# A change to a kernel

A Trainium2 kernel in Tile for eight cores. Each change is traced through the code before it is run; then its result is given, and at the end why.

## The inputs

From the reference program:

~~~python
kernel_name = 'mk_conv_attn_hybrid_d2_conv_nchw512_r4_289ad9'
~~~

The reference program's inputs, by name, type and shape, before any split over the cores:

~~~text
x: bfloat16 [16, 128, 16, 16]
L0_conv_Wq: bfloat16 [16, 128]
L0_conv_bq: bfloat16 [16]
L0_conv_Wk: bfloat16 [16, 128]
L0_conv_bk: bfloat16 [16]
L0_conv_Wv: bfloat16 [128, 128]
L0_conv_bv: bfloat16 [128]
L0_conv_gamma: bfloat16 [1]
L1_attn_Wq: bfloat16 [128, 128]
L1_attn_Wk: bfloat16 [128, 128]
L1_attn_Wv: bfloat16 [128, 128]
L1_attn_Wo: bfloat16 [128, 128]
L1_ffn_router_w: bfloat16 [128, 8]
L1_ffn_router_b: bfloat16 [8]
L1_ffn_w1: bfloat16 [8, 128, 256]
L1_ffn_b1: bfloat16 [8, 256]
L1_ffn_wg: bfloat16 [8, 256, 256]
L1_ffn_bg: bfloat16 [8, 256]
L1_ffn_wv: bfloat16 [8, 256, 256]
L1_ffn_bv: bfloat16 [8, 256]
L1_ffn_w2: bfloat16 [8, 256, 128]
L1_ffn_b2: bfloat16 [8, 128]
~~~

## The kernel

This version passes the check below.

~~~python
import ml_dtypes
import numpy as np
from concourse import mybir
AXES = ("core_a", "core_b", "hbm")
F32 = mybir.dt.float32
F16 = mybir.dt.float16
BF16 = mybir.dt.bfloat16
ACT = mybir.ActivationFunctionType
ALU = mybir.AluOpType
AX = mybir.AxisListType
def input_shard_spec():
    s = {"x": (AXES, None, None, None)}
    for n in ("w1", "wg", "wv"):
        s["L1_ffn_" + n] = (AXES, None, None)
    for n in ("b1", "bg", "bv"):
        s["L1_ffn_" + n] = (AXES, None)
    return s
def _constants():
    eye = np.eye(128, dtype=np.float32)
    idx = np.arange(128)
    blk = (idx[:, None] // 4 == idx[None, :] // 4).astype(np.float32) * 0.25
    small = np.zeros((128, 4), np.float32)
    small[:, 1] = 1e-5
    small[:, 2] = (idx % 32 == 16).astype(np.float32)
    small[:, 3] = -0.5
    c32 = np.concatenate([blk, small], axis=1)
    dT = eye.copy()
    dT[127, :] = -1.0
    dT[:, 127] = 0.0
    e127 = np.zeros((128, 128), np.float32)
    e127[0, 127] = 1.0
    cbf = np.concatenate([eye, dT, e127], axis=1).astype(ml_dtypes.bfloat16)
    return c32, cbf, eye.astype(np.float16), eye
def kernel(tc, ins, outs):
    nc = tc.nc
    out = outs[0]
    groups = [list(range(8))]
    c32d, cbfd, cfhd, cidd = (nc.inline_tensor(a, name=n) for a, n in zip(_constants(), ("c32d", "cbfd", "cfhd", "cidd")))
    ET = mybir.EngineType
    with (
        tc.manual_schedule(engines={ET.PE, ET.DVE, ET.Activation, ET.Pool}),
        tc.sbuf_pool(name="const", bufs=1) as cp,
        tc.sbuf_pool(name="work", bufs=1) as wp,
        tc.sbuf_pool(name="rot", bufs=3) as rp,
        tc.psum_pool(name="pr", bufs=2) as prp,
        tc.psum_pool(name="pl", bufs=1) as plp,
        tc.psum_pool(name="pm", bufs=1) as pmp,
        tc.psum_pool(name="pe", bufs=2) as pep,
        tc.psum_pool(name="ps", bufs=2) as psp,
    ):
        def bank(pool, name):
            return lambda shape, dt=F32: pool.tile(shape, dt, name=name, tag=name)
        pr, pl, pm, pe, ps = bank(prp, "pr"), bank(plp, "pl"), bank(pmp, "pm"), bank(pep, "pe"), bank(psp, "ps")
        mm = nc.tensor.matmul
        x = cp.tile([128, 2, 256], BF16, name="x")
        c32 = cp.tile([128, 132], F32, name="c32")
        idf_ = cp.tile([128, 128], F32, name="idf")
        cbf = cp.tile([128, 3, 128], BF16, name="cbf")
        idh = cp.tile([128, 128], F16, name="idh")
        l0w = cp.tile([128, 2, 128], BF16, name="l0w")
        l0T = cp.tile([128, 2, 4, 32], BF16, name="l0T")
        lkT = cp.tile([128, 16], BF16, name="lkT")
        cols = cp.tile([128, 2], BF16, name="cols")
        bkb = cp.tile([128, 16], BF16, name="bkb")
        bvb = cp.tile([128, 128], BF16, name="bvb")
        brow = cp.tile([128, 768], BF16, name="brow")
        rbb = cp.tile([128, 8], BF16, name="rbb")
        aw = cp.tile([128, 4, 128], BF16, name="aw")
        w1 = cp.tile([128, 256], BF16, name="w1")
        wgv = cp.tile([128, 2, 2, 256], BF16, name="wgv")
        rw = cp.tile([128, 8], BF16, name="rw")
        b2 = cp.tile([128, 128], BF16, name="b2")
        w2 = cp.tile([128, 8, 2, 128], BF16, name="w2")
        B1, BG = 0, 256
        blk, idf = c32[:, 0:128], idf_[:]
        zeps, eps, kone, mhalf = c32[:, 128:130], c32[:, 129:130], c32[:, 130:131], c32[:, 131:132]
        idb, dT, e127 = cbf[:, 0], cbf[:, 1], cbf[:, 2]
        V_, A_, G_, T_ = nc.vector, nc.scalar, nc.gpsimd, nc.tensor
        kT = wp.tile([128, 4, 4, 32], F16, name="kT")
        wqk = cp.tile([128, 2, 8, 32], BF16, name="wqk")
        wvo = cp.tile([128, 2, 128], BF16, name="wvo")
        Kms = [wp.tile([128, 2, 4, 256], F16, name=f"Km{b}") for b in range(2)]
        V = wp.tile([128, 4, 8, 17], F16, name="V")
        nms = [[wp.tile([128, 2, 4, 32], F16, name=f"nm{b}{g}") for g in range(2)] for b in range(2)]
        gts = [wp.tile([128, 256], F16, name=f"gt{b}") for b in range(2)]
        colf = cp.tile([128, 2], F32, name="colf")
        rwf = wp.tile([128, 8], F32, name="rwf")
        ones = wp.tile([128, 128], BF16, name="ones")
        A_.preload_act_table_set("natural_log_exp_and_others")
        nc.sync.dma_start(out=x[:], in_=ins["x"].rearrange("b c h w -> c b (h w)"))
        A_.dma_start(out=c32[:], in_=c32d[:, :])
        V_.memset(l0w[:, 1], 0.0)
        V_.memset(l0T[:, 1], 0.0)
        V_.memset(brow[:], 0.0)
        V_.memset(kT[:], 0.0)
        V_.memset(wqk[:], 0.0)
        V_.memset(Kms[0][:], 0.0)
        G_.memset(cols[:], 0.0)
        nc.sync.dma_start(out=cbf[:], in_=cbfd[:, :].rearrange("p (a c) -> p a c", a=3))
        A_.dma_start(out=l0w[:, 0, :], in_=ins["L0_conv_Wv"][:, :])
        nc.sync.dma_start(out=l0w[0:16, 1, :], in_=ins["L0_conv_Wk"][:, :])
        A_.dma_start(out=l0w[32:48, 1, :], in_=ins["L0_conv_Wq"][:, :])
        nc.sync.dma_start(out=idh[:], in_=cfhd[:, :])
        G_.dma_start(out=bkb[:], in_=ins["L0_conv_bk"][:].unsqueeze(0).to_broadcast([128, 16]))
        G_.dma_start(out=bvb[:], in_=ins["L0_conv_bv"][:].unsqueeze(0).to_broadcast([128, 128]))
        for r in (0, 32, 64):
            G_.dma_start(out=cols[r:r + 16, 0:1], in_=ins["L0_conv_bq"][:].unsqueeze(1))
        G_.dma_start(out=cols[:, 1:2], in_=ins["L0_conv_gamma"][:].unsqueeze(0).to_broadcast([128, 1]))
        for i, n in enumerate(("Wq", "Wk", "Wv", "Wo")):
            nc.sync.dma_start(out=aw[:, i, :], in_=ins["L1_attn_" + n][:, :])
        nc.sync.dma_start(out=w1[:], in_=ins["L1_ffn_w1"].rearrange("e c h -> c (e h)"))
        nc.sync.dma_start(out=brow[0:1, B1:B1 + 256], in_=ins["L1_ffn_b1"][:, :])
        nc.sync.dma_start(out=wgv[:, :, 0], in_=ins["L1_ffn_wg"].rearrange("e (k p) f -> p (e k) f", p=128))
        nc.sync.dma_start(out=wgv[:, :, 1], in_=ins["L1_ffn_wv"].rearrange("e (k p) f -> p (e k) f", p=128))
        nc.sync.dma_start(out=brow[0:1, BG:BG + 256], in_=ins["L1_ffn_bg"][:, :])
        nc.sync.dma_start(out=brow[0:1, BG + 256:BG + 512], in_=ins["L1_ffn_bv"][:, :])
        nc.sync.dma_start(out=rw[:], in_=ins["L1_ffn_router_w"][:, :])
        nc.sync.dma_start(out=rbb[:], in_=ins["L1_ffn_router_b"][:].unsqueeze(0).to_broadcast([128, 8]))
        nc.sync.dma_start(out=idf_[:], in_=cidd[:, :])
        nc.sync.dma_start(out=w2[:], in_=ins["L1_ffn_w2"].rearrange("e (k p) d -> p e k d", p=128))
        Rs = [pr([128, 2, 128]) for _ in range(2)]
        xt = x[:].rearrange("p b (t n) -> p (b t) n", n=128)
        xn = wp.tile([128, 2, 256], F16, name="xn")
        xlo = wp.tile([128, 2, 256], F16, name="xlo")
        x32 = wp.tile([128, 2, 256], F32, name="x32")
        xnt = xn[:].rearrange("p b (t n) -> p (b t) n", n=128)
        xlot = xlo[:].rearrange("p b (t n) -> p (b t) n", n=128)
        mvs, gss, grss, gps = [], [], [], []
        sts = [wp.tile([128, 6], F32, name=f"st{b}") for b in range(2)]
        mvs = [wp.tile([128, 2], F32, name=f"mv{b}") for b in range(2)]
        gss = [wp.tile([128, 3], F32, name=f"gs{b}") for b in range(2)]
        grss = [wp.tile([128, 1], F32, name=f"grs{b}") for b in range(2)]
        for b in range(2):
            V_.bn_stats(sts[b][:], x[:, b])
        for b in range(2):
            V_.bn_aggr(mvs[b][:], sts[b][:])
        for b in range(2):
            V_.scalar_tensor_tensor(mvs[b][:, 1:2], mvs[b][:, 0:1], mvs[b][:, 0:1], mvs[b][:, 1:2], op0=ALU.mult, op1=ALU.add)
        for t in range(4):
            mm(Rs[t // 2][:, t % 2], xt[:, t], idb, start=(t % 2 == 0), stop=False, skip_group_check=True)
        for b in range(2):
            gps.append((pm if b == 0 else pl)([128, 2]))
            mm(gps[b][:], blk, mvs[b][:], start=True, stop=True)
        l0p = pe([128, 2, 128], BF16)
        for i in range(2):
            T_.transpose(l0p[:, i], l0w[:, i], idb)
        lnvs = [wp.tile([128, 1], F32, name=f"glnv{b}") for b in range(2)]
        for b in range(2):
            V_.tensor_tensor(gss[b][:, 0:2], gps[b][:], zeps, op=ALU.add)
            V_.scalar_tensor_tensor(gss[b][:, 2:3], gss[b][:, 0:1], gss[b][:, 0:1], gss[b][:, 1:2], op0=ALU.mult, op1=ALU.subtract)
            A_.activation(lnvs[b][:], gss[b][:, 2:3], ACT.Ln, scale=-1.0)
            A_.activation(grss[b][:], lnvs[b][:], ACT.Exp, scale=-0.5)
        def gn_apply(eng, dst, b):
            eng.tensor_scalar(dst, x[:, b], gss[b][:, 0:1], grss[b][:, 0:1], op0=ALU.subtract, op1=ALU.mult)
        gn_apply(V_, xn[:, 0], 0)
        V_.tensor_copy(lkT[:], l0p[:, 1, 0:16])
        V_.tensor_copy(l0T[:, 1, 0:3, 0:16], l0p[:, 1, 32:48].unsqueeze(1).to_broadcast([128, 3, 16]))
        A_.copy(l0T[:, 0].rearrange("p r d -> p (r d)"), l0p[:, 0])
        gn_apply(V_, xn[:, 1], 1)
        gn_apply(G_, x32[:, 1], 1)
        G_.tensor_tensor(xlo[:, 1], x32[:, 1], xn[:, 1], op=ALU.subtract)
        G_.memset(V[:], 1.0)
        for g in range(2):
            G_.memset(nms[0][g][:], 0.0)
        G_.memset(ones[:], 1.0)
        G_.tensor_copy(rwf[:], rw[:])
        G_.memset(b2[:], 0.0)
        G_.memset(Kms[1][:], 0.0)
        nc.sync.dma_start(out=b2[0:8, :], in_=ins["L1_ffn_b2"][:, :])
        vT = wp.tile([128, 4, 128], F16, name="vT")
        q = wp.tile([128, 4, 128], F16, name="q")
        vkT = wp.tile([128, 2, 128], F16, name="vkT")
        qb = [q[:, 2 * b:2 * b + 2].rearrange("p a b -> p (a b)") for b in range(2)]
        tt = [range(2 * b, 2 * b + 2) for b in range(2)]
        kps, vps, qps, vkps = [], [], [], []
        def l0_kv(b):
            kp = pm([128, 2, 16])
            vp = ps([128, 2, 128])
            for t in tt[b]:
                mm(kp[:, t - 2 * b], xnt[:, t], lkT[:], start=True, stop=True)
            for t in tt[b]:
                mm(vp[:, t - 2 * b], xnt[:, t], l0T[:, 0].rearrange("p r d -> p (r d)"), start=True, stop=True)
            V_.tensor_tensor(
                kT[:, 2 * b:2 * b + 2, 0:3, 0:16],
                kp[:].unsqueeze(2).to_broadcast([128, 2, 3, 16]),
                bkb[:].unsqueeze(1).unsqueeze(1).to_broadcast([128, 2, 3, 16]), op=ALU.add)
            A_.copy(vT[:, 2 * b:2 * b + 2], vp[:])
        def l0_q(b):
            qp = pe([128, 256])
            mm(qp[:], l0T[:, 1].rearrange("p r d -> p (r d)"), xn[:, b], start=True, stop=True)
            A_.activation(qb[b], qp[:], ACT.Identity, bias=colf[:, 0:1])
            qps.append(qp)
        def l0_qlo(b):
            V_.scalar_tensor_tensor(qb[b][32:64], qps[b][32:64], colf[32:64, 0:1], qb[b][32:64], op0=ALU.add, op1=ALU.subtract)
        def l0_vk(b):
            vkp = ps([128, 128])
            for t in tt[b]:
                mm(vkp[:], kT[:, t].rearrange("p r d -> p (r d)"), bvb[:], start=(t == 2 * b), stop=False)
            for t in tt[b]:
                mm(vkp[:], kT[:, t].rearrange("p r d -> p (r d)"), vT[:, t], start=False, stop=(t == 2 * b + 1))
            vkps.append(vkp)
        def l0_vkT(b):
            V_.tensor_scalar(vkT[:, b], vkps[b][:], colf[:, 1:2], None, op0=ALU.mult)
            V_.scalar_tensor_tensor(vkT[64:96, b], vkps[b][64:96], colf[64:96, 1:2], vkT[64:96, b], op0=ALU.mult, op1=ALU.subtract)
        def l0_add(b, src, last=False):
            for t in tt[b]:
                mm(Rs[b][:, t % 2], src[:, t], vkT[:, b] if last else idh[:], start=False, stop=last, skip_group_check=True)
        l0_kv(0)
        A_.copy(colf[:], cols[:])
        l0_q(0)
        gn_apply(V_, x32[:, 0], 0)
        l0_kv(1)
        l0_vk(0)
        V_.tensor_tensor(xlo[:, 0], x32[:, 0], xn[:, 0], op=ALU.subtract)
        l0_q(1)
        l0_add(0, xnt)
        l0_add(1, xnt)
        l0_qlo(0)
        l0_vkT(0)
        l0_add(0, xlot)
        l0_add(0, q, True)
        l0_vk(1)
        def stats(src, name):
            mvt = wp.tile([128, 2, 2], F32, name=f"{name}mv")
            bss = [wp.tile([128, 6], F32, name=f"{name}bs{i}") for i in range(2)]
            for i in range(2):
                V_.bn_stats(bss[i][:], src[:, i])
            for i in range(2):
                V_.bn_aggr(mvt[:, i], bss[i][:])
            return mvt
        def rstd(mvt, name, pw=False):
            rs = wp.tile([128, 2], F32, name=f"{name}rs")
            t = wp.tile([128, 2], F32, name=f"{name}ve")
            if pw:
                V_.tensor_scalar(t[:], mvt[:, :, 1], 1e-5, None, op0=ALU.add)
                G_.tensor_tensor(rs[:], t[:], mhalf.to_broadcast([128, 2]), op=ALU.pow)
            else:
                A_.activation(t[:], mvt[:, :, 1], ACT.Ln, bias=eps)
                A_.activation(rs[:], t[:], ACT.Exp, scale=-0.5)
            return rs
        def scale(src, mvt, rs, name):
            xl = wp.tile([128, 2, 128], F16, name=f"{name}xl")
            for i in range(2):
                V_.tensor_scalar(xl[:, i], src[:, i], mvt[:, i, 0:1], rs[:, i:i + 1], op0=ALU.subtract, op1=ALU.mult)
            return xl
        def flip(xl, pool, eng, name):
            tp = pool([128, 2, 128], F16)
            for i in range(2):
                T_.transpose(tp[:, i], xl[:, i], idh[:])
            a = wp.tile([128, 256], F16, name=name)
            (eng.copy if eng is A_ else eng.tensor_copy)(a[:], tp[:].rearrange("p t n -> p (t n)"))
            return a
        l0_qlo(1)
        l0_vkT(1)
        m0 = stats(Rs[0], "a0")
        r0 = rstd(m0, "a0")
        l0_add(1, xlot)
        l0_add(1, q, True)
        awp = pl([128, 4, 128], BF16)
        for i in range(4):
            T_.transpose(awp[:, i], aw[:, i], idb)
        awv = awp[:].rearrange("p i (h d) -> p i h d", d=16)
        A_.mul(wqk[:, 0, :, 0:16], awv[:, 0], 0.25)
        A_.copy(wqk[:, 1, :, 0:16], awv[:, 1])
        m1 = stats(Rs[1], "a1")
        r1 = rstd(m1, "a1")
        A_.copy(wvo[:], awp[:, 2:4])
        mp = pl([128, 2, 128])
        for k in range(2):
            mm(mp[:, k], brow[:, B1 + 128 * k:B1 + 128 * k + 128], e127, start=(k == 0), stop=False, skip_group_check=True)
            mm(mp[:, k], w1[:, 128 * k:128 * k + 128], dT, start=False, stop=(k == 1), skip_group_check=True)
        w1m = wp.tile([128, 2, 128], F16, name="w1m")
        aa = []
        xl0 = scale(Rs[0], m0, r0, "a0")
        aa.append(flip(xl0, pm, A_, "at0"))
        xl1 = scale(Rs[1], m1, r1, "a1")
        Qs = [wp.tile([128, 2, 256], F16, name=f"Q{b}") for b in range(2)]
        Ks = [wp.tile([128, 2, 256], F16, name=f"K{b}") for b in range(2)]
        def project(b, g, w, pool):
            p = pool([128, 256])
            mm(p[:], wqk[:, w, 4 * g:4 * g + 4].rearrange("p h d -> p (h d)"), aa[b][:], start=True, stop=True)
            return p
        def key_rows(eng, b, g):
            for j in range(4):
                sl = slice(32 * j, 32 * j + 32)
                eng.tensor_copy(Kms[b][sl, g, j], Ks[b][sl, g])
        def values(b):
            vp = pm([128, 2, 8, 16])
            for i in range(2):
                mm(vp[:, i].rearrange("p h d -> p (h d)"), aa[b][:, 128 * i:128 * i + 128], wvo[:, 0], start=True, stop=True)
            A_.copy(V[:, 2 * b:2 * b + 2, :, 0:16].rearrange("p t h d -> p (t h) d"), vp[:].rearrange("p t h d -> p (t h) d"))
        def qk_act(b, g, pool):
            qp = project(b, g, 0, pe)
            kp = project(b, g, 1, pool)
            A_.copy(Qs[b][:, g], qp[:])
            A_.activation(Ks[b][:, g], kp[:], ACT.Identity, bias=kone)
            key_rows(G_, b, g)
        qp = project(0, 0, 0, pe)
        kp = project(0, 0, 1, ps)
        A_.copy(Qs[0][:, 0], qp[:])
        V_.tensor_scalar(Ks[0][:, 0], kp[:], kone, None, op0=ALU.add)
        key_rows(V_, 0, 0)
        aa.append(flip(xl1, pm, A_, "at1"))
        qk_act(0, 1, ps)
        values(0)
        A_.copy(w1m[:], mp[:])
        units = [(b, g, j) for b in range(2) for g in range(2) for j in range(4)]
        ss, sts2, pts, q2s, ops = {}, {}, {}, {}, {}
        def S(u):
            if u >= 16:
                return
            b, g, j = units[u]
            s = ss[u] = ps([128, 2, 256])
            for qt in range(2):
                mm(s[:, qt], Qs[b][:, g, 128 * qt:128 * qt + 128], Kms[b][:, g, j], start=True, stop=True)
        def MAX(u):
            b, g, j = units[u]
            V_.tensor_reduce(nms[b][g][:, :, j, 16], ss[u][:], axis=AX.X, op=ALU.max, negate=True)
        def Q2(G):
            b, g = divmod(G, 2)
            q2p = pm([128, 256])
            mm(q2p[:], wqk[:, 0, 4 * g:4 * g + 4].rearrange("p h d -> p (h d)"), aa[b][:], start=True, stop=False, skip_group_check=True)
            for qt in range(2):
                mm(q2p[:, 128 * qt:128 * qt + 128], nms[b][g][:, qt].rearrange("p h d -> p (h d)"), idh[:], start=False, stop=(qt == 1), skip_group_check=True)
            q2s[G] = rp.tile([128, 256], F16, name="q2")
            A_.copy(q2s[G][:], q2p[:])
        def E(u):
            b, g, j = units[u]
            s = pe([128, 2, 256])
            for kt in range(2):
                mm(s[:, kt], Kms[b][:, g, j, 128 * kt:128 * kt + 128], q2s[u // 4][:], start=True, stop=True)
            pts[u] = rp.tile([128, 2, 256], F16, name="pt", bufs=6)
            A_.activation(pts[u][:], s[:], ACT.Exp)
        def PV(u):
            b, g, j = units[u]
            if u % 8 == 0:
                ops[b] = pl([128, 2, 8, 17])
            h = 4 * g + j
            for qt in range(2):
                for kt in range(2):
                    mm(ops[b][:, qt, h], pts[u][:, kt, 128 * qt:128 * qt + 128], V[:, 2 * b + kt, h], start=(kt == 0), stop=(kt == 1))
        ons, ots = {}, {}
        def normalise(b):
            rl = rp.tile([128, 2, 8, 1], F32, name="rl")
            V_.reciprocal(rl[:], ops[b][:, :, :, 16:17])
            ons[b] = rp.tile([128, 2, 8, 16], F16, name="on")
            V_.tensor_tensor(ons[b][:], ops[b][:, :, :, 0:16], rl[:].to_broadcast([128, 2, 8, 16]), op=ALU.mult)
        def attn_flip(b, eng):
            otp = pm([128, 2, 128], F16)
            for qt in range(2):
                T_.transpose(otp[:, qt], ons[b][:, qt].rearrange("p h d -> p (h d)"), idh[:])
            ots[b] = rp.tile([128, 2, 128], F16, name="ot")
            (eng.copy if eng is A_ else eng.tensor_copy)(ots[b][:], otp[:])
        def attn_add(b):
            for qt in range(2):
                mm(Rs[b][:, qt], ots[b][:, qt], wvo[:, 1], start=False, stop=True, skip_group_check=True)
        xrs = [wp.tile([128, 2, 128], F32, name=f"xr{b}") for b in range(2)]
        xfs = [wp.tile([128, 2, 128], F32, name=f"xf{b}") for b in range(2)]
        t2s = [wp.tile([128, 2, 128], F16, name=f"t2{b}") for b in range(2)]
        scs = [wp.tile([128, 2, 8], F32, name=f"sc{b}") for b in range(2)]
        tops = [wp.tile([128, 2, 8], F32, name=f"top{b}") for b in range(2)]
        exs = [wp.tile([128, 2, 8], F32, name=f"ex{b}") for b in range(2)]
        msks = [wp.tile([128, 2, 8], F32, name=f"msk{b}") for b in range(2)]
        ds = [wp.tile([128, 2, 8], F32, name=f"d{b}") for b in range(2)]
        zs = [wp.tile([128, 2, 1], F32, name=f"z{b}") for b in range(2)]
        Gs = [wp.tile([128, 2, 8], F16, name=f"G{b}") for b in range(2)]
        dgs = [wp.tile([128, 4, 2, 2, 128], F16, name=f"dg{b}") for b in range(2)]
        th = wp.tile([128, 2, 8], F32, name="th")
        om = wp.tile([128, 2, 8], F32, name="om")
        trs, us, mts, rts, xhs, xTs = {}, {}, {}, {}, {}, {}
        def copy(eng, dst, src):
            (eng.copy if eng is A_ else eng.tensor_copy)(dst, src)
        def r_raw(b, eng):
            copy(eng, xrs[b][:], Rs[b][:])
            trs[b] = pm([128, 2, 128])
            for i in range(2):
                T_.transpose(trs[b][:, i], xrs[b][:, i], idf)
            G_.tensor_copy(t2s[b][:], xrs[b][:])
        def r_dot(b, eng):
            copy(eng, xfs[b][:], trs[b][:])
            us[b] = pm([128, 2, 8])
            for i in range(2):
                mm(us[b][:, i], xfs[b][:, i], rwf[:], start=True, stop=True)
        def r_score(b):
            for i in range(2):
                V_.scalar_tensor_tensor(scs[b][:, i], nsum[:], mts[b][:, i, 0:1], us[b][:, i], op0=ALU.mult, op1=ALU.add)
            for i in range(2):
                V_.scalar_tensor_tensor(scs[b][:, i], scs[b][:, i], rts[b][:, i:i + 1], rbb[:], op0=ALU.mult, op1=ALU.add)
            for i in range(2):
                V_.max(tops[b][:, i], scs[b][:, i])
            V_.tensor_tensor(ds[b][:], scs[b][:], tops[b][:, :, 0:1].to_broadcast([128, 2, 8]), op=ALU.subtract)
            V_.tensor_tensor(msks[b][:], scs[b][:], tops[b][:, :, 1:2].to_broadcast([128, 2, 8]), op=ALU.is_ge)
        def r_gate(b):
            V_.reduce_sum(zs[b][:], exs[b][:], axis=AX.X)
            V_.reciprocal(zs[b][:], zs[b][:])
            for i in range(2):
                V_.scalar_tensor_tensor(Gs[b][:, i], exs[b][:, i], zs[b][:, i], msks[b][:, i], op0=ALU.mult, op1=ALU.mult)
        def r_diag(b, e2):
            G_.tensor_tensor(
                dgs[b][:, e2],
                idh[:].unsqueeze(1).unsqueeze(1).to_broadcast([128, 2, 2, 128]),
                Gs[b][:, :, 2 * e2:2 * e2 + 2].unsqueeze(3).to_broadcast([128, 2, 2, 128]),
                op=ALU.mult,
            )
        def r_gT(b, eng):
            gtp = pm([128, 2, 128], F16)
            for i in range(2):
                T_.transpose(gtp[0:8, i], Gs[b][:, i], idh[:])
            copy(eng, gts[b][0:8, :], gtp[0:8].rearrange("p t n -> p (t n)"))
        ys, gqs, sgs, xgs, acs = {}, {}, {}, {}, {}
        def gate(p):
            b, e2 = divmod(p, 4)
            gb = (pm if p == 0 else pl)([128, 2, 2, 128])
            xgs[p] = rp.tile([128, 2, 2, 128], F16, name="xg")
            xgv = xgs[p][:].rearrange("p e t n -> p t e n")
            for t in range(2):
                if p == 0:
                    for i in range(2):
                        mm(gb[:, t, i], Gs[b][:, t, i:i + 1].to_broadcast([128, 128]), idh[:], start=True, stop=True)
                else:
                    mm(gb[:, t].rearrange("p e n -> p (e n)"), xhs[b][:, t], dgs[b][:, e2, t].rearrange("p e n -> p (e n)"), start=True, stop=True)
            if p == 0:
                V_.tensor_tensor(xgv, gb[:], xTs[b][:].rearrange("p (t n) -> p t n", t=2).unsqueeze(2).to_broadcast([128, 2, 2, 128]), op=ALU.mult)
            else:
                A_.copy(xgv, gb[:])
        def GQ(e):
            if e >= 16:
                return
            b, i = divmod(e, 8)
            gqs[e] = ps([128, 2, 256])
            for f in range(2):
                mm(gqs[e][:, f], wall[:, i, 128 * f:128 * f + 128], xTs[b][:], start=True, stop=True)
        def SILU(e):
            sgs[e] = rp.tile([128, 2, 256], BF16, name="sg", bufs=4)
            A_.activation(sgs[e][:], gqs[e][:], ACT.Silu)
        def VQ(e):
            b, i = divmod(e, 8)
            vq = pe([128, 2, 256])
            for f in range(2):
                mm(vq[:, f], wall[:, i, 256 + 128 * f:384 + 128 * f], xgs[e // 2][:, e % 2].rearrange("p t n -> p (t n)"), start=True, stop=True)
            acs[e] = rp.tile([128, 2, 256], BF16, name="ac", bufs=5)
            V_.tensor_tensor(acs[e][:], vq[:], sgs[e][:], op=ALU.mult)
        def W2(e):
            b, i = divmod(e, 8)
            if i == 0:
                ys[b] = pr([128, 256])
            for f in range(2):
                mm(ys[b][:], w2[:, i, f], acs[e][:, f], start=(i == 0 and f == 0), stop=(i == 7 and f == 1), skip_group_check=True)
            if i == 3:
                for t in range(2):
                    mm(ys[b][:, 128 * t:128 * t + 128], t2s[b][:, t], idh[:], start=False, stop=False, skip_group_check=True)
                mm(ys[b][:], b2[:], gts[b][:], start=False, stop=False, skip_group_check=True)
        nsum = wp.tile([128, 8], F32, name="nsum")
        wown = wp.tile([128, 512], BF16, name="wown")
        wall = wp.tile([128, 8, 512], BF16, name="wall")
        S(0)
        S(1)
        for u in range(16):
            MAX(u)
            if u == 0:
                qk_act(1, 0, pe)
            elif u == 1:
                qk_act(1, 1, pe)
            elif u == 2:
                values(1)
                fp = pl([128, 512])
                mm(fp[:], e127, brow[:, BG:BG + 512], start=True, stop=False)
            elif u == 3:
                for k in range(2):
                    mm(fp[:], w1m[:, k], wgv[:, k].rearrange("p a f -> p (a f)"), start=False, stop=(k == 1))
            elif u == 4:
                Q2(0)
                A_.copy(wown[:], fp[:])
                with tc.collective(replica_groups=groups, shared_outs=[wall[:]], sems=1) as cc:
                    (recv,) = cc.sems
                    inc = cc.remote_dma_broadcast_einops(wall[:], wown[:], remote_sem=recv, repeat="R p f -> S p R f")
                    cc.wait_inc(recv, inc, acquire=[wall[:]])
                for g in range(2):
                    G_.memset(nms[1][g][:], 0.0)
                for b in range(2):
                    G_.memset(gts[b][:], 0.0)
            elif u == 5:
                rp_ = pl([128, 8])
                mm(rp_[:], ones[:], rw[:], start=True, stop=True)
                V_.tensor_scalar(nsum[:], rp_[:], -1.0, None, op0=ALU.mult)
            elif u == 6:
                E(0)
                E(1)
            elif u == 7:
                E(2)
            elif u == 8:
                Q2(1)
                E(3)
                PV(0)
                PV(1)
            elif u == 9:
                PV(2)
                PV(3)
            elif u == 10:
                E(4)
                E(5)
            elif u == 11:
                E(6)
            elif u == 12:
                PV(4)
                E(7)
                PV(5)
                Q2(2)
            elif u == 13:
                PV(6)
            elif u == 14:
                PV(7)
                E(8)
                E(9)
                normalise(0)
            S(u + 2)
        attn_flip(0, A_)
        E(10)
        attn_add(0)
        Q2(3)
        E(11)
        PV(8)
        PV(9)
        r_raw(0, V_)
        mts[0] = stats(xrs[0], "f0")
        E(12)
        rts[0] = rstd(mts[0], "f0")
        r_dot(0, V_)
        PV(10)
        E(13)
        PV(11)
        xhs[0] = scale(xrs[0], mts[0], rts[0], "f0")
        G_.memset(xhs[0][:, :, 127:128], 1.0)
        r_score(0)
        E(14)
        PV(12)
        xTs[0] = flip(xhs[0], pm, V_, "fT0")
        A_.activation(exs[0][:], ds[0][:], ACT.Exp)
        E(15)
        PV(13)
        r_gate(0)
        for e2 in range(1, 4):
            r_diag(0, e2)
        A_.preload_act_table_set("silu_and_others")
        GQ(0)
        gate(0)
        PV(14)
        GQ(1)
        r_gT(0, V_)
        PV(15)
        normalise(1)
        every = wp.tile([128, 2, 8, 256], BF16, name="every")
        ov = out.rearrange("(r b) c h w -> b c r (h w)", b=2)
        with tc.collective(replica_groups=groups, shared_outs=[every[:]], sems=2) as cc:
            def send(b):
                yo = wp.tile([128, 256], BF16, name=f"yo{b}")
                A_.copy(yo[:], ys[b][:])
                inc = cc.remote_dma_broadcast_einops(every[:, b], yo[:], remote_sem=cc.sems[b], repeat="R p f -> S p R f")
                cc.wait_inc(cc.sems[b], inc, acquire=[every[:, b]])
                nc.sync.dma_start(out=ov[b], in_=every[:, b])
            for e in range(16):
                SILU(e)
                VQ(e)
                if e % 2 == 0 and e < 14:
                    gate(e // 2 + 1)
                if e >= 1:
                    W2(e - 1)
                GQ(e + 2)
                if e == 0:
                    attn_flip(1, A_)
                    attn_add(1)
                    r_raw(1, A_)
                elif e == 1:
                    mts[1] = stats(xrs[1], "f1")
                    rts[1] = rstd(mts[1], "f1", True)
                elif e == 2:
                    r_dot(1, A_)
                    xhs[1] = scale(xrs[1], mts[1], rts[1], "f1")
                    G_.memset(xhs[1][:, :, 127:128], 1.0)
                elif e == 3:
                    r_score(1)
                    A_.activation(th[:], ds[1][:], ACT.Tanh, scale=0.5)
                    xTs[1] = flip(xhs[1], pm, A_, "fT1")
                elif e == 4:
                    V_.tensor_scalar(om[:], th[:], -1.0, 1.0, op0=ALU.mult, op1=ALU.add)
                    V_.reciprocal(om[:], om[:])
                    V_.scalar_tensor_tensor(exs[1][:], th[:], 1.0, om[:], op0=ALU.add, op1=ALU.mult)
                    r_gate(1)
                    for e2 in range(4):
                        r_diag(1, e2)
                elif e == 5:
                    r_gT(1, A_)
                if e == 8:
                    send(0)
            W2(15)
            send(1)
~~~

## The check

Each version is built for the chip and then run in the instruction-level simulator with its race detector on. The run must end, and the outputs must be finite and agree with the reference within bounds. A version can fail by a data race, a semaphore race, a deadlock, NaN or inf, wrong values, a read of memory that it has not written, or a refusal by the build. The simulator fills memory that was never written with NaN and refuses most reads of bytes that still belong to an earlier tile. Tile gives a tile its slot at its first write; tiles of one tag take their slots in the order in which the code first writes them, while other ready work may be reordered; a deadlock over slots is found when the kernel is built.

## Change 1, to the kernel above

~~~diff
--- before.py
+++ after.py
@@ -214,12 +214,13 @@
         V_.tensor_tensor(xlo[:, 0], x32[:, 0], xn[:, 0], op=ALU.subtract)
         l0_q(1)
         l0_add(0, xnt)
+        l0_vkT(0)
+        l0_qlo(0)
+        l0_add(0, xlot)
+        l0_vk(1)
         l0_add(1, xnt)
-        l0_qlo(0)
-        l0_vkT(0)
-        l0_add(0, xlot)
+        l0_qlo(1)
         l0_add(0, q, True)
-        l0_vk(1)
         def stats(src, name):
             mvt = wp.tile([128, 2, 2], F32, name=f"{name}mv")
             bss = [wp.tile([128, 6], F32, name=f"{name}bs{i}") for i in range(2)]
@@ -250,7 +251,6 @@
             a = wp.tile([128, 256], F16, name=name)
             (eng.copy if eng is A_ else eng.tensor_copy)(a[:], tp[:].rearrange("p t n -> p (t n)"))
             return a
-        l0_qlo(1)
         l0_vkT(1)
         m0 = stats(Rs[0], "a0")
         r0 = rstd(m0, "a0")
@@ -265,11 +265,6 @@
         m1 = stats(Rs[1], "a1")
         r1 = rstd(m1, "a1")
         A_.copy(wvo[:], awp[:, 2:4])
-        mp = pl([128, 2, 128])
-        for k in range(2):
-            mm(mp[:, k], brow[:, B1 + 128 * k:B1 + 128 * k + 128], e127, start=(k == 0), stop=False, skip_group_check=True)
-            mm(mp[:, k], w1[:, 128 * k:128 * k + 128], dT, start=False, stop=(k == 1), skip_group_check=True)
-        w1m = wp.tile([128, 2, 128], F16, name="w1m")
         aa = []
         xl0 = scale(Rs[0], m0, r0, "a0")
         aa.append(flip(xl0, pm, A_, "at0"))
@@ -301,6 +296,11 @@
         V_.tensor_scalar(Ks[0][:, 0], kp[:], kone, None, op0=ALU.add)
         key_rows(V_, 0, 0)
         aa.append(flip(xl1, pm, A_, "at1"))
+        mp = pl([128, 2, 128])
+        for k in range(2):
+            mm(mp[:, k], brow[:, B1 + 128 * k:B1 + 128 * k + 128], e127, start=(k == 0), stop=False, skip_group_check=True)
+            mm(mp[:, k], w1[:, 128 * k:128 * k + 128], dT, start=False, stop=(k == 1), skip_group_check=True)
+        w1m = wp.tile([128, 2, 128], F16, name="w1m")
         qk_act(0, 1, ps)
         values(0)
         A_.copy(w1m[:], mp[:])
@@ -457,11 +457,15 @@
         S(1)
         for u in range(16):
             MAX(u)
+            S(u + 2)
             if u == 0:
                 qk_act(1, 0, pe)
             elif u == 1:
+                rp_ = pl([128, 8])
+                mm(rp_[:], ones[:], rw[:], start=True, stop=True)
                 qk_act(1, 1, pe)
             elif u == 2:
+                V_.tensor_scalar(nsum[:], rp_[:], -1.0, None, op0=ALU.mult)
                 values(1)
                 fp = pl([128, 512])
                 mm(fp[:], e127, brow[:, BG:BG + 512], start=True, stop=False)
@@ -480,75 +484,73 @@
                 for b in range(2):
                     G_.memset(gts[b][:], 0.0)
             elif u == 5:
-                rp_ = pl([128, 8])
-                mm(rp_[:], ones[:], rw[:], start=True, stop=True)
-                V_.tensor_scalar(nsum[:], rp_[:], -1.0, None, op0=ALU.mult)
-            elif u == 6:
                 E(0)
                 E(1)
+            elif u == 6:
+                E(2)
             elif u == 7:
-                E(2)
+                E(3)
+                PV(0)
             elif u == 8:
                 Q2(1)
-                E(3)
-                PV(0)
                 PV(1)
+                PV(2)
             elif u == 9:
-                PV(2)
+                E(4)
+                E(5)
                 PV(3)
             elif u == 10:
-                E(4)
-                E(5)
+                E(6)
             elif u == 11:
-                E(6)
+                E(7)
+                PV(4)
             elif u == 12:
-                PV(4)
-                E(7)
                 PV(5)
                 Q2(2)
+                PV(6)
             elif u == 13:
-                PV(6)
-            elif u == 14:
                 PV(7)
+                normalise(0)
                 E(8)
                 E(9)
-                normalise(0)
-            S(u + 2)
-        attn_flip(0, A_)
-        E(10)
-        attn_add(0)
-        Q2(3)
-        E(11)
+            elif u == 14:
+                attn_flip(0, A_)
+                E(10)
+                attn_add(0)
+            elif u == 15:
+                E(11)
+                Q2(3)
+        r_raw(0, V_)
         PV(8)
         PV(9)
-        r_raw(0, V_)
         mts[0] = stats(xrs[0], "f0")
         E(12)
         rts[0] = rstd(mts[0], "f0")
+        E(13)
         r_dot(0, V_)
         PV(10)
-        E(13)
         PV(11)
         xhs[0] = scale(xrs[0], mts[0], rts[0], "f0")
         G_.memset(xhs[0][:, :, 127:128], 1.0)
+        E(14)
+        xTs[0] = flip(xhs[0], pm, A_, "fT0")
         r_score(0)
-        E(14)
         PV(12)
-        xTs[0] = flip(xhs[0], pm, V_, "fT0")
+        E(15)
         A_.activation(exs[0][:], ds[0][:], ACT.Exp)
-        E(15)
         PV(13)
+        GQ(0)
         r_gate(0)
         for e2 in range(1, 4):
             r_diag(0, e2)
         A_.preload_act_table_set("silu_and_others")
-        GQ(0)
+        PV(14)
+        PV(15)
         gate(0)
-        PV(14)
         GQ(1)
+        normalise(1)
         r_gT(0, V_)
-        PV(15)
-        normalise(1)
+        attn_flip(1, V_)
         every = wp.tile([128, 2, 8, 256], BF16, name="every")
         ov = out.rearrange("(r b) c h w -> b c r (h w)", b=2)
         with tc.collective(replica_groups=groups, shared_outs=[every[:]], sems=2) as cc:
@@ -561,36 +563,36 @@
             for e in range(16):
                 SILU(e)
                 VQ(e)
-                if e % 2 == 0 and e < 14:
-                    gate(e // 2 + 1)
-                if e >= 1:
-                    W2(e - 1)
+                if e in (0, 2, 4, 7, 8, 10, 12):
+                    gate((e + 2) // 2)
                 GQ(e + 2)
                 if e == 0:
-                    attn_flip(1, A_)
                     attn_add(1)
                     r_raw(1, A_)
-                elif e == 1:
                     mts[1] = stats(xrs[1], "f1")
                     rts[1] = rstd(mts[1], "f1", True)
                 elif e == 2:
                     r_dot(1, A_)
+                elif e == 3:
                     xhs[1] = scale(xrs[1], mts[1], rts[1], "f1")
                     G_.memset(xhs[1][:, :, 127:128], 1.0)
-                elif e == 3:
                     r_score(1)
+                elif e == 4:
+                    xTs[1] = flip(xhs[1], pm, A_, "fT1")
                     A_.activation(th[:], ds[1][:], ACT.Tanh, scale=0.5)
-                    xTs[1] = flip(xhs[1], pm, A_, "fT1")
-                elif e == 4:
-                    V_.tensor_scalar(om[:], th[:], -1.0, 1.0, op0=ALU.mult, op1=ALU.add)
-                    V_.reciprocal(om[:], om[:])
-                    V_.scalar_tensor_tensor(exs[1][:], th[:], 1.0, om[:], op0=ALU.add, op1=ALU.mult)
+                    G_.tensor_scalar(om[:], th[:], -1.0, 1.0, op0=ALU.mult, op1=ALU.add)
+                    G_.tensor_scalar(th[:], th[:], 1.0, None, op0=ALU.add)
+                    G_.tensor_tensor(exs[1][:], th[:], om[:], op=ALU.divide)
+                elif e == 5:
                     r_gate(1)
                     for e2 in range(4):
                         r_diag(1, e2)
-                elif e == 5:
+                elif e == 6:
                     r_gT(1, A_)
-                if e == 8:
+                if e >= 2:
+                    W2(e - 2)
+                if e == 9:
                     send(0)
+            W2(14)
             W2(15)
             send(1)
~~~

### Trace

1. Hunks in order.
   - L0: `l0_vkT(0)` moves before `l0_qlo(0)`, and `l0_vk(1)` and `l0_qlo(1)` move earlier (tags `ps`, `pe`, banks `Rs`).
   - `mp`/`w1m` (tag `pl`) move after the `at1` flip.
   - `S(u + 2)` moves directly behind `MAX(u)`.
   - `rp_` (`pl`) moves from u=5 to u=1, and its reader to u=2.
   - E/PV/normalise/attn_flip/Q2(3) are renumbered (`pe`, `pm`, `pl`, `pt`).
   - In the tail, `flip(xhs[0])` goes to ACT and precedes `r_score(0)` (`pm`). `GQ(0)`, PV(14), PV(15), normalise(1) and `attn_flip(1, V_)` move.
   - In the e loop, gate trips become (0,2,4,7,8,10,12), batch-1 router steps shift, three Pool ops replace three DVE ops, W2 lags by two, and send(0) goes to e=9.

2. L0 part. `ps` sequence: vp0, vp1, vkp0, vkp1. vkp1 needs vp1 released, whose reader `A_.copy(vT...)` is issued inside `l0_kv(1)`, earlier. `l0_vkT(0)` reads vkp0, written by `l0_vk(0)` before it. `l0_qlo(1)` reads `qps[1]`, appended by `l0_q(1)` above. `l0_add(0, q, True)` still follows `l0_qlo(0)` and `l0_vkT(0)`, and `stats(Rs[0])` still follows it. The added terms are sums into one open group; the only `start` writes are the early identity matmuls. Order within the sum changes rounding only.

3. `pl` (one slot): gps1, awp, mp, rp_, fp, ops0, ops1, gates. mp's first PE write waits for awp's readers, the two `wqk` ops and `A_.copy(wvo...)`, all issued earlier on ACT. rp_ at u=1 waits for `A_.copy(w1m[:], mp[:])`, issued before the loop; ACT's work ahead of it needs only earlier projections. fp at u=2 waits for the `nsum` op, placed on DVE before it. `nsum` is allocated before the loop, and `ones` and `rw` are written long before. ops0 at PV(0), u=7, waits for `A_.copy(wown[:], fp[:])` at u=4. ops1 at PV(8) waits for normalise(0) at u=13. Each release depends on earlier work.

4. S order. u=0: MAX(0) frees s0, S(2) takes it. u=2: S(4) reads `Kms[0]` g=1, made by `qk_act(0, 1, ps)` before the loop. u=6: S(8) reads batch 1, g=0, from `qk_act` at u=0. u=10: S(12) reads that of u=1. u=14 and 15 return at `u >= 16`.

5. Q2 needs four maxima. Q2(1) at u=8 follows MAX(7), Q2(2) at u=12 follows MAX(11), and Q2(3) at u=15 follows MAX(15). E(0) u=5 after Q2(0) u=4; E(4) u=9 after Q2(1); E(8) u=13 after Q2(2); E(12) after Q2(3).

6. `pt`, six slots: E(k) needs PV(k-6). E(6) u=10 with PV(0) u=7; E(7) u=11 with PV(1) u=8; E(10) u=14 with PV(4) u=11; E(11) u=15 with PV(5) u=12; E(12), E(13) after PV(6), PV(7); E(14), E(15) after PV(8), PV(9). Every PV follows its own E. normalise(0) follows PV(7).

7. `pm` in the tail, one slot. `r_dot(0)` writes `us[0]`, and its last readers are in `r_score(0)`. `flip(xhs[0], pm, A_, "fT0")` now comes before that. Is this a slot cycle? The transposes on PE wait until `us[0]` is released by DVE. r_score(0) reads `nsum`, `mts`, `rts`, `us` and `rbb`. `us` comes from PE instructions ahead of the transposes, and `rts` from ACT instructions ahead of E(13)'s Exp. DVE's preceding work, `scale(xrs[0]...)`, needs nothing from the flip. The flip copy is on ACT, so DVE does not sit behind it; with the old `V_` it would have. PE blocks, DVE finishes r_score, the slot frees, PE continues: a stall, not a cycle. Slots are granted at the first write, so `us` keeps its bytes until then. The edge exists only across engines and does not close.

8. Then ACT: flip copy, E(15)'s Exp, and the `exs[0]` Exp reading `ds[0]` from r_score; all available. GQ(0) takes a `ps` slot freed by MAX(14) and needs `wall` and `xTs[0]`. `wall` is covered by `acquire=[wall[:]]`; each core sent its `wown` at u=4, before GQ(0), so no core awaits a peer's tail.

9. `pm` continues: gate(0), gtp, otp1. gate(0) waits for the flip's ACT copy. gtp waits for gate(0)'s DVE multiply. DVE then does normalise(1), needing PV(15), which PE issues before gate(0); next the gtp copy and the otp copy. PE and DVE orders agree. gate(1) at e=0 takes `pl` after normalise(1).

10. Loop trips. Gates: e=0→1, 2→2, 4→3, 7→4, 8→5, 10→6, 12→7; VQ(8) needs gate 4, present from e=7. `xg` has three slots: gate(4) needs VQ(2), VQ(3) done; gate(7) needs VQ(8), VQ(9). gate(4) reads `dgs[1]` from e=5. GQ(8) is issued at e=6, and `xTs[1]` is written at e=4.
    - `pm`: trs1 (e=0), us1 (e=2), flip (e=4), gtp (e=6); us1 is read at e=3, before the flip.
    - `ac`, five slots: VQ(e) needs W2(e-5), run at e-3. `sg`, four slots, is freed by VQ.
    - W2(0) at e=2 takes a `pr` slot that r_raw(0) freed; W2(8) at e=10 takes Rs[1]'s, read by r_raw(1) at e=0. W2(7) runs at e=9, ahead of send(0) in the same trip. W2(11) at e=13 reads `gts[1]`, from e=6. W2(14) and W2(15) precede send(1).

11. Pool arithmetic: om = 1 − t, th becomes 1 + t, exs = (1 + t)/(1 − t) with t = tanh(d/2), which is exp(d). `ds` is at most 0, so 1 − t lies in [1, 2] and no division by zero arises. All operands are F32 in SBUF, so the Trainium skill's ban on PSUM for this engine is not touched. Back-to-back dependent Pool ops work on the same partitions, hence the same Q7 core. `divide` on this engine is not documented by the Trainium skill; the kernel already issues `pow` there as a tensor_tensor.

12. Weighing. No missing writer, no slot cycle and no reordered accumulation was found. The riskiest new access is the `pm` write of the fT0 flip ahead of `us[0]`'s readers; it is closed by `xTs[0] = flip(xhs[0], pm, A_, "fT0")` using ACT, leaving DVE free to run r_score(0). Residual doubt is the builder's treatment of that slot order and of the Pool divide. The forecast is a pass.

Verdict before the run: it passes the check (chance of passing: 82 in 100).

### Result

The version was refused by the build.

~~~text
AssertionError: tensor_tensor on nc.gpsimd: divide with in0 dt.float32, in1 dt.float32 and out dt.float32 has no Pool-engine datapath: with a floating-point out the Pool engine runs only pow, or add, subtract and mult on floating-point inputs (neuron-cc: NCC_IBIR766 "the Pool engine only supports pow/add/subtract/mult for float TensorTensor", or NCC_IXCG966 / NCC_IXCG083 when in0 is a 32- or 64-bit integer); use nc.vector.tensor_tensor
~~~

## Trying a fix

The build refuses a `tensor_tensor` on `nc.gpsimd` with `divide` and dt.float32 for in0, in1 and out: for a floating-point out the Pool engine takes only pow, add, subtract and mult. The only such line is `G_.tensor_tensor(exs[1][:], th[:], om[:], op=ALU.divide)` at e == 4, added by the change. `th` then holds 1 + t and `om` holds 1 - t, so a repair must supply (1 + t)/(1 - t). `V_.reciprocal(om[:], om[:])` followed by a Pool `mult` does so, with the reciprocal that the passing kernel already used on the same tile. This keeps both affine operations and the product on Pool, where moving the whole division to VectorE would take the product back. The other `G_.tensor_tensor` lines use subtract, pow and mult, so none repeats the slip.

~~~diff
--- before.py
+++ after.py
@@ -583,5 +583,6 @@
                     G_.tensor_scalar(om[:], th[:], -1.0, 1.0, op0=ALU.mult, op1=ALU.add)
                     G_.tensor_scalar(th[:], th[:], 1.0, None, op0=ALU.add)
-                    G_.tensor_tensor(exs[1][:], th[:], om[:], op=ALU.divide)
+                    V_.reciprocal(om[:], om[:])
+                    G_.tensor_tensor(exs[1][:], th[:], om[:], op=ALU.mult)
                 elif e == 5:
                     r_gate(1)
~~~

The refused operation is gone, and mult on float32 is in the message's allowed list. The new handover is Pool to VectorE to Pool on `om`; Tile orders it, and the reciprocal needs nothing issued later, so no cycle arises. `om` is in [1, 2] before the reciprocal, and no tile is added. The remaining risk is a fault that the refusal hid: the Pool `tensor_scalar` forms, or the many slot moves, of which the `fT0` flip before `r_score(0)` is the most delicate. A pass is more likely. Chance of passing: 84 in 100.

The patched version passed the check.

The run confirms that the refusal is gone and that the check passes; it was not made on a chip. The patch cures the fault for the check: the refused operation is replaced and the quotient kept. It gives up one of the three Pool operations in part, because the reciprocal runs on VectorE again, with a handover there and back. One `nc.vector.tensor_tensor` divide, which the message advises, is untried.

## Why change 1 failed

The deciding rule is the one in the message: whether Pool runs a `tensor_tensor` goes by the operation and the dtypes, apart from shape, slots or order. Before the change these lines were safe because `V_.reciprocal(om[:], om[:])` and the `scalar_tensor_tensor` with `op1=ALU.mult` formed the quotient on the Vector engine, and Pool's part in this step began only at `r_diag`.

On a chip. The build refuses this version, so no program exists and nothing reaches a chip.

The trace in hindsight. Step 11 went wrong. It stopped on the right line, but wrote "the kernel already issues `pow` there as a tensor_tensor" and went on. Acceptance of `pow` says nothing about `divide`; the step checked the arithmetic, memory, dtype, range and Q7 core, but left open whether the engine runs the operation. The printed code gave a warning: every Pool tensor_tensor in the kernel before the change is subtract, mult or pow, while this quotient was built from a Vector reciprocal and a multiply. Step 12 named the divide as residual doubt, yet ranked the `pm` slot order of the `fT0` flip as the riskiest access.

The slot and order checks in steps 2 to 10 fit the pass of the patched version, which keeps that order.

To carry over. When a change moves elementwise work to the Pool engine, check each ALU op against what that engine runs for the output's dtype: a floating-point tensor_tensor there takes pow, or add, subtract and mult on floating-point inputs, so a divide has to go elsewhere: as in the patched version, into a reciprocal on the Vector engine and a multiply.
